# A change to a kernel

A Trainium2 kernel in raw Bass. Each change is traced through the code before it is run; then its result is given, and at the end why.

## The inputs

The reference program's inputs, by name, type and shape:

~~~text
L0_attn_x: float32 [4, 512, 256]
L0_attn_Wx: float32 [512, 256]
L0_attn_Wz: float32 [512, 256]
L0_attn_WB: float32 [8192, 256]
L0_attn_WC: float32 [8192, 256]
L0_attn_Wdt: float32 [64, 256]
L0_attn_Wlam: float32 [64, 256]
L0_attn_Wth: float32 [4096, 256]
L0_attn_A_log: float32 [64]
L0_attn_Bn_w: float32 [128]
L0_attn_Cn_w: float32 [128]
L0_attn_B_bias: float32 [64, 128]
L0_attn_C_bias: float32 [64, 128]
L0_attn_Wout: float32 [256, 512]
L0_ffn_Wr: float32 [64, 256]
L0_ffn_Wg: float32 [64, 256, 96]
L0_ffn_Wu: float32 [64, 256, 96]
L0_ffn_Wd: float32 [64, 96, 256]
~~~

## The kernel

This version passes the check below. Parts that the changes do not touch are left out, as marked.

~~~python
from contextlib import ExitStack, nullcontext
import numpy as np
import concourse.bass as bass
from concourse import mybir
F32 = mybir.dt.float32
F32R = mybir.dt.float32r
I32, U32 = mybir.dt.int32, mybir.dt.uint32
ALU = mybir.AluOpType
ACT = mybir.ActivationFunctionType
AX_X = mybir.AxisListType.X
P = 128
BATCH, SEQ, D = 4, 512, 256
SG = 2
KD = D // P
NE, NI, TOPK = 64, 96, 8
TT = SEQ // P
RT = SG * TT
NH2 = BATCH // SG
NBK = 2 * NE
NXG, NWD, NYS = 3, 4, 3
NI2 = 2 * NI
SLOTS = NBK * P
NH, HP, NS = 64, 8, 128
NP = NH // 2
CL = 64
NC = SEQ // CL
# ... lines 27 to 31 left out
BCW, THW = 4 * KD * P, KD * P
# ... lines 33 to 36 left out
class Signal:
    def __init__(self, every, ctx, nc, name, ahead=0, unit=1):
        self.sem, self.first, self.unit = ctx.enter_context(nc.semaphore(name)), 1 + ahead, unit
        every.append(self)
    def at(self, n):
        return n * self.unit + self.first
def split_matmul(e, dst, pairs, start, stop):
    n, c, ins = len(pairs) * 3, 0, None
# ... lines 45 to 50 left out
def build(nc, x_in, w_gu, w_down, w_router, w_att, w_x, w_z, w_dtl, w_dth, a_log, w_out, bias_in, norm_w_in,
          rank_in, ident_in, cst_in, out):
    with ExitStack() as ctx:
        signals = []
        def ev(name, ahead=0):
            return Signal(signals, ctx, nc, name, ahead)
        def arr(name):
            return Signal(signals, ctx, nc, name, unit=16)
        def soft(name):
            return Signal(signals, ctx, nc, name, ahead=-1, unit=16)
        def sb_in(c):
            return lambda name, shape, dt=F32: c.enter_context(nc.sbuf_tensor(name, shape, dt))
        bank = [ctx.enter_context(nc.psum_tensor(f"bank{i}", [P, SEQ], F32)) for i in range(8)]
        sb = sb_in(ctx)
        xs = sb("xs", [P, BATCH, KD, SEQ])
        xn = sb("xn", [P, KD, SEQ + 2])
        xh, xl = sb("xh", [P, KD, SEQ], F32R), sb("xl", [P, KD, SEQ], F32R)
        xc, sq = sb("xc", [P, KD, SEQ]), sb("sq", [P, KD, SEQ])
# ... lines 69 to 71 left out
        ident = sb("ident", [P, P])
# ... lines 73 to 80 stand in the diff
        constant = lambda n: cst[:, CST[n][0]:CST[n][0] + CST[n][1]]
# ... lines 82 to 87 stand in the diff
            std1, rstd1 = sb("std1", [P, TT]), sb("rstd1", [P, TT])
            lmax, wsum, wrec = sb("lmax", [P, RT]), sb("wsum", [P, RT]), sb("wrec", [P, RT])
# ... lines 90 to 101 stand in the diff
            wd = [sb(f"wd{i}", [NI, D]) for i in range(NWD)]
# ... lines 103 to 106 left out
            acc = [sb(f"acc{i}", [P, D]) for i in range(2)]
# ... lines 108 to 113 left out
        xd, yd = ([nc.dram_tensor(f"{n}{i}", [SLOTS, D], F32, kind="Internal").ap() for i in range(NH2)] for n in ("xd", "yd"))
        watt_dram = nc.dram_tensor("watt_dram", [NP, P, 2, ATW], F32R, kind="Internal").ap().bitcast(F32)
        attn_ctx = ctx
        sb = sb_in(attn_ctx)
# ... lines 118 to 122 left out
        sqt = sb("sqt", [P, 2, SEQ])
# ... lines 124 to 130 stand in the diff
        st = sb("st", [P, 32 * NC])
        ysb = sb("ysb", [P, TT, DIN])
        decay_t = sb("decay_t", [P, NC, NP, 2])
        dt_bc, al_bc = ([sb(f"{n}{i}", [P, SEQ]) for i in range(2)] for n in ("dt_bc", "al_bc"))
# ... lines 135 to 141 stand in the diff
        wdtl_sb = xbc[2][:, 0, 0:KD * 2 * NH].rearrange("p (k n) -> p k n", k=KD)
        wdth_sb = xbc[2][:, 1, 0:KD * NH].rearrange("p (k n) -> p k n", k=KD)
        neg_a = sb("neg_a", [NH, 1])
        bias = sb("bias", [P, NP, 4])
        norm_w = sb("norm_w", [P, 4])
        stdr = decay_t[0:8, :, :, :].rearrange("p k q a -> p (k q a)")
# ... lines 148 to 153 stand in the diff
        afr = ths
        dth = rot[0][0:NH, 0, :]
        alpha = rot[0][0:NH, 1, :]
# ... lines 157 to 167 left out
        row_dram = nc.dram_tensor("row_dram", [NP, 2, ROWW], F32, kind="Internal").ap()
        rr_dram = [nc.dram_tensor(f"rr_dram{i}", [8, SEQ], F32, kind="Internal").ap() for i in range(2)]
        a_const, a_x = arr("a_const"), arr("a_x")
        a_wgu, a_out = arr("a_wgu"), arr("a_out")
        a_zf, a_sc = [arr(f"a_zf{i}") for i in range(NH2)], [soft(f"a_sc{i}") for i in range(NH2)]
        a_xg, a_wd, a_ys = ([arr(f"{n}{i}") for i in range(c)] for n, c in (("a_xg", NXG), ("a_wd", NWD), ("a_ys", NYS)))
        a_yk = [soft(f"a_yk{i}") for i in range(TOPK)]
        e_init, e_phase = ev("e_init"), ev("e_phase")
        e_mean, e_xc, e_sq, e_var, e_std, e_rstd, e_xn, e_xh, e_xl = (
            ev(n) for n in "e_mean e_xc e_sq e_var e_std e_rstd e_xn e_xh e_xl".split())
        e_lg, e_sub, e_ex, e_chain, e_mask, e_rank, e_tc, e_row = (
            ev(n) for n in "e_lg e_sub e_ex e_chain e_mask e_rank e_tc e_row".split())
        e_idx, e_owner, e_w8, e_xtT, e_xt = (ev(n) for n in "e_idx e_owner e_w8 e_xtT e_xt".split())
        e_xgT, e_xe, e_gu, e_sl, e_hh, e_hTm, e_hT, e_dn, e_ys = (
            ev(n) for n in "e_xgT e_xe e_gu e_sl e_hh e_hTm e_hT e_dn e_ys".split())
        e_cm, e_aT = ev("e_cm"), ev("e_aT")
        e_xo = ev("e_xo")
        def end_phase(e, n):
            e.drain().then_inc(e_phase.sem, 1)
            e.wait_ge(e_phase.sem, e_phase.at(5 * (n + 1)))
            e.nop(nofuse=True)
        def stream(s):
            if isinstance(s, int):
                return lambda k: xs[:, s, k, :]
            return lambda k: xs[:, bass.ds(s, 1), k, :].rearrange("p a t -> p (a t)")
# ... lines 193 to 195 left out
        def layernorm_pe(e, r, streams):
            runs = [(r + i, x) + LN_TILES[i] for i, x in enumerate(streams)]
            for r, x, xc, sq, xn, h, l, std, rstd, mb, vb in runs:
                for k in range(KD):
                    ins = e.matmul(mb[:, :], mean_w[:, :], x(k), start=k == 0, stop=k == KD - 1)
                ins.then_inc(e_mean.sem, 1)
            for r, x, xc, sq, xn, h, l, std, rstd, mb, vb in runs:
                e.wait_ge(e_sq.sem, e_sq.at(r + 1))
                for t in range(TT):
                    for k in range(KD):
                        ins = e.matmul(vb[:, t:t + 1], sq[:, k, t * P:(t + 1) * P], mean_w[:, 0:1], start=k == 0, stop=k == KD - 1)
                ins.then_inc(e_var.sem, 1)
            for r, x, xc, sq, xn, h, l, std, rstd, mb, vb in runs:
                e.wait_ge(e_rstd.sem, e_rstd.at(r + 1))
                for t in range(TT):
                    ins = e.matmul(mb[:, t * P:(t + 1) * P], rstd[:, t:t + 1].to_broadcast([P, P]), ident[:, :], start=True, stop=True)
                ins.then_inc(e_rb.sem, 1)
        def layernorm_dve(e, r, streams, b=None):
            runs = [(r + i, x) + LN_TILES[i] for i, x in enumerate(streams)]
            for r, x, xc, sq, xn, h, l, std, rstd, mb, vb in runs:
                e.wait_ge(e_mean.sem, e_mean.at(r + 1))
                for k in range(KD):
                    ins = e.tensor_tensor(xc[:, k, :], x(k), mb[:, :], ALU.subtract)
                ins.then_inc(e_xc.sem, 1)
            for r, x, xc, sq, xn, h, l, std, rstd, mb, vb in runs:
                e.wait_ge(e_std.sem, e_std.at(r + 1))
                e.reciprocal(rstd[:, :], std[:, :]).then_inc(e_rstd.sem, 1)
            for r, x, xc, sq, xn, h, l, std, rstd, mb, vb in runs:
                e.wait_ge(e_rb.sem, e_rb.at(r + 1))
                for k in range(KD):
                    e.tensor_tensor(xn[:, k, 0:SEQ], xc[:, k, :], mb[:, :], ALU.mult).then_inc(e_xn.sem, 1)
            for r, x, xc, sq, xn, h, l, std, rstd, mb, vb in runs if b is not None else ():
                for k in range(KD):
                    e.wait_ge(e_xh.sem, e_xh.at(KD * b + k + 1))
                    e.tensor_tensor(l[:, k, :], xn[:, k, 0:SEQ], h[:, k, :].bitcast(F32), ALU.subtract).then_inc(e_xl.sem, 1)
        def layernorm_act(e, r, streams, b=None):
            runs = [(r + i, x) + LN_TILES[i] for i, x in enumerate(streams)]
            for r, x, xc, sq, xn, h, l, std, rstd, mb, vb in runs:
                e.wait_ge(e_xc.sem, e_xc.at(r + 1))
                e.activation(sq[:, :, :], xc[:, :, :], ACT.Square).then_inc(e_sq.sem, 1)
            for r, x, xc, sq, xn, h, l, std, rstd, mb, vb in runs:
                e.wait_ge(e_var.sem, e_var.at(r + 1))
                e.activation(std[:, :], vb[:, 0:TT], ACT.Sqrt, bias=eps_ln[:, 0:1]).then_inc(e_std.sem, 1)
            for r, x, xc, sq, xn, h, l, std, rstd, mb, vb in runs if b is not None else ():
                for k in range(KD):
                    e.wait_ge(e_xn.sem, e_xn.at(KD * r + k + 1))
                    e.activation(h[:, k, :], xn[:, k, 0:SEQ], ACT.Copy).then_inc(e_xh.sem, 1)
# ... lines 243 to 245 left out
        xtb = [bank[6], bank[7], bank[2], bank[3]]
        xTb, gub, hTb, dnb, aTb = bank[0:2], bank[2:4], bank[4], bank[5:7], bank[7]
        half_streams = lambda h: [stream(h * SG + s) for s in range(SG)]
        per_half = lambda a, h, n: a[:, h * n:h * n + n] if isinstance(h, int) else a[:, bass.ds(h * n, n)]
        def route_pe(e, g, h, r):
            e.wait_ge(e_xt.sem, e_xt.at(4 * g))
            e.wait_ge(e_owner.sem, e_owner.at(g))
            layernorm_pe(e, r, half_streams(h))
            for s in range(SG):
                x = (xn, xn1)[s]
                e.wait_ge(e_xn.sem, e_xn.at(KD * (r + s + 1)))
                for t in range(TT):
                    for k in range(KD):
                        ins = e.matmul(lgb[:, (s * TT + t) * NE:(s * TT + t + 1) * NE], x[:, k, t * P:(t + 1) * P], wr_sb[:, k, :],
                                       start=k == 0, stop=k == KD - 1)
                ins.then_inc(e_lg.sem, 1)
            for p in range(4):
                x = (xn, xn1)[p // 2]
                for t in range(2):
                    for k in range(KD):
                        c = (p % 2) * 2 + t
                        ins = e.transpose(xtb[p][:, (t * KD + k) * P:(t * KD + k + 1) * P], x[:, k, c * P:(c + 1) * P], ident[:, :])
                ins.then_inc(e_xtT.sem, 1)
            e.wait_ge(e_mask.sem, e_mask.at(g + 1))
            e.matmul(rkb[:, :], before[:, :], chosen[:, :, :].rearrange("p t n -> p (t n)"), start=True, stop=False, skip_group_check=True)
            for t in range(RT - 1):
                n = RT - 1 - t
                e.matmul(rkb[:, (t + 1) * NE:].rearrange("p (t n) -> p t n", n=NE), every[:, :],
                         chosen[:, t, :].unsqueeze(1).to_broadcast([P, n, NE]), start=False, stop=t == RT - 2, skip_group_check=True)
            for t in range(RT):
                ins = e.matmul(cntb, every[:, :], chosen[:, t, :], start=t == 0, stop=t == RT - 1)
            ins.then_inc(e_rank.sem, 1)
            e.wait_ge(e_tc.sem, e_tc.at(g + 1))
            e.transpose(rowb, ecol[:, 0:1], ident[:, :]).then_inc(e_row.sem, 1)
        def route_act(e, g, h, r):
            layernorm_act(e, r, half_streams(h))
            e.wait_ge(e_sub.sem, e_sub.at(g + 1))
# ... lines 283 to 289 stand in the diff
                ins.then_inc(e_chain.sem, 1)
# ... lines 291 to 298 left out
            e.wait_ge(e_lg.sem, e_lg.at(SG * (g + 1)))
# ... lines 300 to 335 left out
            e.scalar_tensor_tensor(per_half(idx, h, RT * TOPK), slot[:, :], 4.0, fourth[:, :], ALU.mult, ALU.add).then_inc(e_idx.sem, 1)
            step(e.tensor_scalar(past[:, :], cumb[:, :], col[:, 0:1], None, ALU.is_le))
            e.tensor_reduce(ecol[:, :], past[:, :], AX_X, ALU.add).then_inc(e_tc.sem, 1)
            for k in range(TOPK):
# ... lines 340 to 342 left out
                if k == 0:
                    e.wait_ge(e_row.sem, e_row.at(g + 1))
                    e.tensor_scalar(per_half(owner, h, NBK), rowb, float(NE - 1), None, ALU.min).then_inc(e_owner.sem, 1)
            e.nop(nofuse=True).then_inc(e_w8.sem, 1)
# ... lines 347 to 352 stand in the diff
                e.wait_ge(e_idx.sem, e_idx.at(g + 1))
                e.wait_ge(e_xt.sem, e_xt.at(4 * (g + 1)))
                e.wait_ge(a_zf[h].sem, a_zf[h].at(8))
            for k in range(TOPK):
# ... lines 357 to 375 stand in the diff
                if u >= 2:
                    e.wait_ge(e_aT.sem, e_aT.at(u - 1))
                e.tensor_scalar(acc[u % 2][:, :], yk[:, k, :], w, None, ALU.mult).then_inc(e_cm.sem, 1)
            else:
# ... lines 380 to 393 stand in the diff
        def blocks_pe(e, c):
# ... lines 395 to 415 left out
            def h_in_rows(n):
                e.wait_ge(e_hh.sem, e_hh.at(B + n + 1))
                e.wait_ge(e_hT.sem, e_hT.at(B + n))
                e.transpose(hTb[0:NI, 0:P], hh[n % 2][:, :], ident[:, :]).then_inc(e_hTm.sem, 1)
            def down(n):
# ... lines 421 to 424 left out
                e.matmul(dnb[n % 2][:, 0:D], hT[n % 2][:, :], wd[n % NWD][:, :], start=True, stop=True).then_inc(e_dn.sem, 1)
            e.wait_ge(e_w8.sem, e_w8.at(NH2 * (c + 1)))
            e.wait_ge(e_xt.sem, e_xt.at(4 * NH2 * (c + 1)))
# ... lines 428 to 444 left out
        def blocks_act(e, c):
            B = c * LB
            def feature_rows(n):
# ... lines 448 to 450 left out
                e.activation(xgT[n % 2][:, :, :].rearrange("p k c -> p (k c)"), xTb[n % 2][:, 0:D], ACT.Copy).then_inc(e_xe.sem, 1)
# ... lines 452 to 459 left out
        def blocks_dve(e, c):
            B = c * LB
            def hidden(n):
# ... lines 463 to 465 left out
                e.tensor_tensor(hh[n % 2][:, :], sg[n % 2][:, :], gub[n % 2][:, NI:NI2], ALU.mult).then_inc(e_hh.sem, 1)
# ... lines 467 to 471 left out
            def y_out(n):
                e.wait_ge(e_dn.sem, e_dn.at(B + n + 1))
                f = (B + n) // 4
                if n % 4 == 0:
                    e.wait_ge(a_ys[f % NYS].sem, a_ys[f % NYS].at(f // NYS))
                e.tensor_copy(ys[f % NYS][:, n % 4, :], dnb[n % 2][:, 0:D]).then_inc(e_ys.sem, 1)
# ... lines 478 to 494 left out
        def blocks_sp(e, c):
            B = c * LB
            def owners(n):
                e.load(sp_regs, owner[0:1, n:n + 4])
                return [e.snap(v, min_val=0, max_val=NE - 1) for v in sp_regs]
            def load_x(q):
                h, m, r = q // (NBK // 4), q % (NBK // 4), B // 4 + q
                if m == 0:
                    e.wait_ge(a_sc[h].sem, a_sc[h].at(RT * TOPK * (c + 1)))
                if r >= NXG:
                    e.wait_ge(e_xgT.sem, e_xgT.at(4 * (r - NXG + 1)))
                e.dma_start(xg[r % NXG][:, :, :].rearrange("p b d -> p (b d)"), by_four(xd[h], m)).then_inc(a_xg[r % NXG].sem, 16)
            def load_down(n, v):
                if B + n >= NWD:
                    e.wait_ge(e_dn.sem, e_dn.at(B + n - NWD + 1))
                e.dma_start(wd[n % NWD][:, :], w_down[bass.ds(v, 1), :, :].rearrange("a i d -> (a i) d")).then_inc(a_wd[n % NWD].sem, 16)
            def store_y(q):
                h, m, r = q // (NBK // 4), q % (NBK // 4), B // 4 + q
                e.wait_ge(e_ys.sem, e_ys.at(4 * (r + 1)))
                e.dma_start(by_four(yd[h], m), ys[r % NYS][:, :, :].rearrange("p b d -> p (b d)")).then_inc(a_ys[r % NYS].sem, 16)
            e.wait_ge(a_zf[1].sem, a_zf[1].at(8))
            e.wait_ge(e_owner.sem, e_owner.at(NH2 * (c + 1)))
# ... lines 517 to 519 left out
            if c == 0:
                e.wait_ge(e_w8.sem, e_w8.at(NH2))
            load_x(0)
            load_x(1)
            for n in range(LB + 4):
# ... lines 525 to 529 left out
                    store_y(n // 4 - 1)
# ... lines 531 to 562 stand in the diff
                e.dma_start(wgu[:, n], w_gu[:, n]).then_inc(a_wgu.sem, 16)
# ... lines 564 to 569 stand in the diff
                dst = xd[h].rearrange("(p b) d -> p (b d)", p=P)[:, i * n * D:(i + 1) * n * D]
                src = xg[2][:, 0:w, :].rearrange("p a d -> p (a d)").unsqueeze(1).to_broadcast([P, n // w, w * D])
                e.dma_start(dst.rearrange("p (b d) -> p b d", d=w * D), src).then_inc(a_zf[h].sem, 16)
# ... lines 573 to 588 left out
        e_S, e_sm, e_H, e_Y, e_yev = ev("e_S", 1), ev("e_sm"), ev("e_H", 2), ev("e_Y", 3), ev("e_yev")
# ... lines 590 to 599 left out
        def prep_pe(e, b, r):
            def inner(t):
                for k in range(KD):
                    ins = e.matmul(xbanks[t][:, :], xn[:, k, t * P:(t + 1) * P], wx_sb[:, k, :], start=k == 0, stop=k == KD - 1)
                ins.then_inc(e_p2.sem, 1)
            e.wait_ge(a_aw.sem, a_aw.at(6 * (b + 1)))
            for k in range(KD):
                ins = e.matmul(W[0][0:NH, :], wdth_sb[:, k, :], xn[:, k, 0:SEQ], start=k == 0, stop=k == KD - 1)
            for s in range(2):
                for t in range(TT):
                    for k in range(KD):
                        ins = e.matmul(W[1 + s][:, t * P:(t + 1) * P], xn[:, k, t * P + s:(t + 1) * P + s], wdtl_sb[:, k, :],
                                       start=k == 0, stop=k == KD - 1)
            ins.then_inc(e_p1.sem, 1)
            e.wait_ge(e_xl.sem, e_xl.at(KD * (b + 1)))
            A_pe(e, b * NP, 0, None if is_first(b) else (b - 1) * (NP // 2) + 1)
            inner(0)
            inner(1)
            ss_pe(e, b * NP, 0)
            A_pe(e, b * NP + 1, 1, None if is_first(b) else (b - 1) * (NP // 2) + 1)
            e.wait_ge(e_pd.sem, e_pd.at(b * PREP_STEPS + 3))
            inner(2)
            inner(3)
            ss_pe(e, b * NP + 1, 1)
            e.wait_ge(e_p4.sem, e_p4.at(b + 1))
            e.nop(nofuse=True)
            for k in range(NC):
                ins = e.matmul(W[2][CL:P, k * CL:(k + 1) * CL], dect[:, k * CL:(k + 1) * CL], ident[0:NH, 0:NH],
                               start=True, stop=True)
            ins.then_inc(e_p5.sem, 1)
            A_pe(e, b * NP + 2, 2, None if is_first(b) else (b - 1) * (NP // 2) + 2)
# ... lines 631 to 882 left out
        def A_dve(e, m, types):
            for ty in types:
                e.wait_ge(e_X.sem, e_X.at(4 * m + 2 * ty + 2))
                e.wait_ge(e_ssm.sem, e_ssm.at(2 * (m - 1) + ty + 1))
                e.tensor_tensor(sqs[:, ty, :], XBANK[1][:, :], sqt[:, ty, :], ALU.add).then_inc(e_sqs.sem, 1)
# ... lines 888 to 896 left out
        def R_sp(e, gm, par, cnt):
# ... lines 898 to 909 left out
            for a in range(2):
                src = rr_dram[par].rearrange("(g a) t -> a g t", a=2)[a:a + 1]
                e.dma_start(rr_bc[par][CL * a:CL * a + CL, :, :], src.to_broadcast([CL, 4, SEQ])).then_inc(a_rr[par].sem, 16)
        def F_dve1(e, n, j, cnt):
# ... lines 914 to 917 left out
            for ty, dst in ((0, e_xb), (1, e_xcc)):
                r = rr_bc[par][:, (j % 2) * 2 + ty, :]
                both = xbc[j][:, 2 * ty:2 * ty + 2, :]
                e.tensor_tensor(both, both, r.unsqueeze(1).to_broadcast([P, 2, SEQ]), ALU.mult).then_inc(dst.sem, 1)
        def F_dve2(e, n, j, cnt):
# ... lines 923 to 925 left out
            e.tensor_tensor_scan(dk, constant("shift_mask"), al_bc[j % 2][:, :], 0.0, ALU.add, ALU.mult).then_inc(e_D.sem, 1)
# ... lines 927 to 930 left out
            e.scalar_tensor_tensor(xwp[p2][:, :].rearrange("p (c w) -> p c w", w=PW), dend, constant("last_row"),
                                             x1p[j][:, :].rearrange("p (c w) -> p c w", w=PW), ALU.add, ALU.mult).then_inc(e_xw.sem, 1)
# ... lines 933 to 953 left out
        e_own, e_Dp = ev("e_own"), ev("e_Dp")
        def own_pool(e, n, q):
            blocks = lambda a: a.rearrange("p (c w) -> p c w", w=CL)
# ... lines 957 to 963 stand in the diff
            e.tensor_tensor(dks[j % 2], dks[j % 2], own, ALU.add).then_inc(e_Dp.sem, 1)
        def XP_act(e, n, j, q):
            e.wait_ge(e_Y.sem, e_Y.at(n - 3))
            for dst, src in ((x1p, x1),):
# ... lines 968 to 974 stand in the diff
# ... lines 975 to 993 left out
        def K_act(e, p, j):
            for eo in range(2):
                e.wait_ge(e_bte.sem, e_bte.at(2 * p + eo + 1))
                e.wait_ge(e_S.sem, e_S.at(p))
                e.activation(btr[:, eo, :], W[1 + eo][:, :], ACT.Copy).then_inc(e_bt.sem, 1)
# ... lines 999 to 1020 left out
# ... lines 1021 to 1029 stand in the diff
        def Y1_pe(e, p, j, yev):
# ... lines 1031 to 1047 left out
        def Y_dve(e, p, q4, n, nfr_done):
# ... lines 1049 to 1055 left out
            e.tensor_tensor(y4(ytmp), y4(YB[CL:P, :]), dec, ALU.mult).then_inc(e_ym.sem, 1)
# ... lines 1057 to 1099 left out
        def turn_act(e, b, it, first, last):
            N, Q, NB = b * NP + it * UN, it * UN, NP // UN
            for j in range(UN):
# ... lines 1103 to 1108 stand in the diff
                    XP_act(e, n + 1, j + 1, q + 1)
# ... lines 1110 to 1122 left out
        def turn_pool(e, b, it, first, last):
            N, Q, NB = b * NP + it * UN, it * UN, NP // UN
            for j in range(UN):
# ... lines 1126 to 1131 stand in the diff
                if is_first(b) and not last:
                    wb_split_pool(e, q + 4, j, it * 2 + j // 2 + 2)
# ... lines 1134 to 1137 left out
        def turn_dve(e, b, it, first, last):
            N, Q, NB = b * NP + it * UN, it * UN, NP // UN
            for j in range(UN):
# ... lines 1141 to 1158 left out
                if K:
# ... lines 1160 to 1165 stand in the diff
                    if last and j >= 2:
                        F_dve3(e, n, j, q, [1])
                    K_dve2(e, p, jp, b * NB + it + (j > 0))
# ... lines 1169 to 1223 left out
        def pairs_act(e, b):
# ... lines 1225 to 1237 left out
            z_act(e, b, 2)
# ... lines 1239 to 1244 stand in the diff
                    th_split_pool(e, i, i, None)
# ... lines 1246 to 1299 left out
        def tail_pe(e, b):
            e.wait_ge(e_sz.sem, e_sz.at(KI * (b + 1)))
            e.wait_ge(e_yev.sem, e_yev.at((b + 1) * (NP // UN)))
            for f in range(KI):
# ... lines 1304 to 1309 stand in the diff
                    ins = e.matmul(bank[4 + m][:, :], wo_sb[:, f, m * P:(m + 1) * P], gated[:, f, :], start=f == 0, stop=f == KI - 1)
                ins.then_inc(e_o.sem, 1)
        def tail_dve(e, b, s):
            e.wait_ge(e_Y.sem, e_Y.at((b + 1) * NP))
            for f in range(KI):
# ... lines 1315 to 1325 stand in the diff
            for v in signals[n::5]:
                if v.first:
                    e.sem_inc(v.sem, v.first)
        @block.tensor
        def _(e):
# ... lines 1331 to 1333 left out
            e.wait_ge(e_init.sem, e_init.at(3))
# ... lines 1335 to 1350 stand in the diff
            e.wait_ge(a_const.sem, a_const.at(NCONST))
            e.activation(before[:, :], rank_raw[:, 0:P], ACT.Copy)
            e.activation(every[:, :], rank_raw[:, P:2 * P], ACT.Copy)
            e.activation(col[:, :], rank_raw[:, 2 * P:], ACT.Copy).then_inc(e_init.sem, 1)
# ... lines 1355 to 1368 stand in the diff
            e.memset(mean_w[:, :], 1.0 / D)
# ... lines 1370 to 1372 left out
            e.memset(half_pi[:, :], float(np.pi / 2))
# ... lines 1374 to 1385 stand in the diff
            e.memset(xg[2][:, :, :], 0.0)
            e.memset(top[:, :, :], 0.0).then_inc(e_init.sem, 1)
# ... lines 1388 to 1403 stand in the diff
            sp_regs.extend(e.alloc_register(f"sp_owner{i}") for i in range(4))
            e.dma_start(rank_raw[:, :], rank_in).then_inc(a_const.sem, 16)
            e.dma_start(ident[:, :], ident_in).then_inc(a_const.sem, 16)
            e.dma_start(wr_sb[:, :, :], w_router).then_inc(a_const.sem, 16)
            e.dma_start(cst[:, :], cst_in).then_inc(a_const.sem, 16)
            for s in range(BATCH):
                e.dma_start(xs[:, s], seq_of(x_in, s)).then_inc(a_x.sem, 16)
            e.wait_ge(e_init.sem, e_init.at(3))
# ... lines 1412 to 1430 stand in the diff
    x = a["L0_attn_x"].transpose(0, 2, 1).reshape(BATCH, KD, P, SEQ).transpose(0, 2, 1, 3)
    gate_up = np.concatenate([a["L0_ffn_Wg"], a["L0_ffn_Wu"]], axis=2)
# ... lines 1433 to 1440 left out
    bias = np.concatenate([per_row(a["L0_attn_B_bias"]), per_row(a["L0_attn_C_bias"])], axis=2)
    nw = np.concatenate([np.tile(a[w].reshape(NS // 2, 2), (2, 1)) for w in ("L0_attn_Bn_w", "L0_attn_Cn_w")], axis=1)
# ... lines 1443 to 1452 stand in the diff
    arrays = {
# ... lines 1454 to 1482 left out
~~~

## The check

Each version is built for the chip and then run in the instruction-level simulator with its race detector on. The run must end, and the outputs must be finite and agree with the reference within bounds. A version can fail by a data race, a semaphore race, a deadlock, NaN or inf, wrong values, a read of memory that it has not written, or a refusal by the build. The simulator fills memory that was never written with NaN and refuses most reads of bytes that still belong to an earlier tile.

## Change 1, to the kernel above

~~~diff
--- before.py
+++ after.py
@@ -73,8 +73,8 @@
         wr_sb = sb("wr_sb", [P, KD, NE])
         CST = {}
         at_col = 0
-        for n, w in (("shift_mask", SEQ), ("diag_mask", SEQ), ("last_row", 1), ("head_mask", 32 * (NC - 1)),
-                     ("chunk_mask", P), ("one_hot", P + 6)):
+        for n, w in (("shift_mask", SEQ), ("diag_mask", CL), ("last_row", 1), ("head_mask", 4),
+                     ("chunk_mask", 2), ("one_hot", P + 6)):
             CST[n] = (at_col, w)
             at_col += w
         cst = sb("cst", [P, at_col])
@@ -82,6 +82,11 @@
         one_hot = constant("one_hot")
         before, every = sb("before", [P, P], F32R), sb("every", [P, P], F32R)
         col = sb("col", [P, 2])
+        idx = sb("idx", [P, NH2 * RT * TOPK], U32)
+        w8 = sb("w8", [P, NH2 * RT, TOPK])
+        owner = sb("owner", [1, NH2 * NBK], I32)
+        keep = sb("keep", [P, RT, D])
+        ic = [sb(f"ic{i}", [P, 1], U32) for i in range(2)]
         with ExitStack() as ffn_ctx:
             sb = sb_in(ffn_ctx)
             wgu = sb("wgu", [P, NE, KD, NI2])
@@ -90,12 +95,9 @@
             top, slot8 = sb("top", [P, RT, TOPK]), sb("slot8", [P, RT, TOPK])
             nblk, cumb, base, past = (sb(n, [P, NE]) for n in ("nblk", "cumb", "base", "past"))
             ecol = sb("ecol", [P, 1])
-            idx = sb("idx", [P, NH2 * RT * TOPK], U32)
-            w8 = sb("w8", [P, NH2 * RT, TOPK])
-            owner = sb("owner", [1, NH2 * NBK], I32)
-            xt = sb("xt", [P, NH2 * RT, D])
-            yk = xt[:, 0:RT, :]
-            rank_raw = xt[:, RT:, :].rearrange("p t d -> p (t d)")[:, 0:2 * P + 2]
+            xt = [keep, sb("xt1", [P, RT, D])]
+            yk = keep
+            rank_raw = xt[1][:, :, :].rearrange("p t d -> p (t d)")[:, 0:2 * P + 2]
             xg = [xh[:, :, :].bitcast(F32).rearrange("p k (b d) -> p (k b) d", d=D), xl[:, :, :].bitcast(F32).rearrange("p k (b d) -> p (k b) d", d=D),
                   sb("xg2", [P, 4, D])]
             slot, nth, fourth = (sb(n, [P, RT * TOPK]) for n in ("slot", "nth", "fourth"))
@@ -124,7 +126,7 @@
         sqs = sb("sqs", [P, 2, SEQ])
         btr = sb("btr", [P, 2, SEQ])
         x1 = sb("x1", [P, NH, TT, HP])
-        rho, cinv = sb("rho", [P, NH, TT]), sb("cinv", [P, TT, NH])
+        rho = sb("rho", [P, NH, TT])
         x1p = [sb(f"x1p{i}", [P, P]) for i in range(4)]
         xwp = [sb(f"xwp{i}", [P, P]) for i in range(2)]
         st_in = bank[7][:, 256:512]
@@ -135,7 +137,9 @@
         end_bc = [sb(f"end_bc{i}", [P, 32 * NC]) for i in range(4)]
         rr_bc = [sb(f"rr_bc{i}", [P, 4, SEQ]) for i in range(2)]
         wb, th = ([sb(f"{n}{i}", [P, 2, w], F32R) for i in range(2)] for n, w in (("wb", BCW), ("th", THW)))
-        wb_raw, th_raw = sb("wb_raw", [P, BCW]), sb("th_raw", [P, THW])
+        wb_raw, th_raw = keep[:, 0:4, :].rearrange("p t d -> p (t d)"), sb("th_raw", [P, D])
+        acc4, ykq = keep[:, 4:8, :], sb("ykq", [P, D])
+        stage = [ykq, th_raw]
         wx_sb = xbc[3][:, 0:KD, :]
         wz_sb = xbc[0][:, 0:KD, :]
         wo_sb = xbc[0][:, KD:, :].rearrange("p a b -> p (a b)").rearrange("p (f m) -> p f m", f=KI)
@@ -148,6 +152,7 @@
         rc_in, rc = sb("rc_in", [P, 32]), sb("rc", [P, 32])
         dks = [xc[:, i, :] for i in range(2)]
         m1, own = sq[:, 0, :], sq[:, 1, :]
+        cinv = sq[:, 0, 0:TT * NH].rearrange("p (t n) -> p t n", t=TT)
         one, cum = sb("one", [P, 1]), sb("cum", [P, SEQ])
         ones = one[:, :].to_broadcast([P, SEQ])
         ytmp = cum[0:CL, :]
@@ -283,7 +288,7 @@
             e.activation(ex[:, :, :], lg[:, :, :], ACT.Exp).then_inc(e_ex.sem, 1)
             for p in range(4):
                 e.wait_ge(e_xtT.sem, e_xtT.at(4 * g + p + 1))
-                e.activation(per_half(xt, h * 4 + p, 2).rearrange("p t d -> p (t d)"), xtb[p][:, :], ACT.Copy).then_inc(e_xt.sem, 1)
+                e.activation(xt[h][:, 2 * p:2 * p + 2, :].rearrange("p t d -> p (t d)"), xtb[p][:, :], ACT.Copy).then_inc(e_xt.sem, 1)
         def route_dve(e, g, h, r):
             n = [0]
             def step(ins, alone=False):
@@ -347,6 +352,7 @@
             assert n[0] <= CHAIN
             for _ in range(CHAIN - n[0]):
                 e.sem_inc(e_chain.sem, 1)
+        GI = {0: 0, 2: 1, 3: 2}
         def scatter_pool(e, g, t):
             h = g % NH2
             if t == 0:
@@ -357,19 +363,19 @@
                 c = (h * RT + t) * TOPK + k
                 if h == 1:
                     e.wait_ge(e_hh.sem, e_hh.at((g - 1) * NBK + (t * TOPK + k) * 7 // 4))
-                e.indirect_dma_start(xd[h], bass.IndirectOffsetOnAxis(idx[:, c:c + 1], 0), xt[:, h * RT + t, :], None).then_inc(a_sc[h].sem, 16)
+                e.indirect_dma_start(xd[h], bass.IndirectOffsetOnAxis(idx[:, c:c + 1], 0), xt[h][:, t, :], None).then_inc(a_sc[h].sem, 16)
         def gather_pool(e, g, t):
-            h = g % NH2
+            h, v = g % NH2, GI[g]
             if t == 0:
                 for i in range(NYS):
                     e.wait_ge(a_ys[i].sem, a_ys[i].at((NBK // 4 * (g + 1) - i + NYS - 1) // NYS))
                 e.wait_ge(a_sc[0].sem, a_sc[0].at(RT * TOPK * (g // NH2 + 1)))
             for k in range(TOPK):
                 c = (h * RT + t) * TOPK + k
-                e.wait_ge(e_cm.sem, e_cm.at((g * RT + t - 1) * TOPK + k + 1 if g + t else 0))
+                e.wait_ge(e_cm.sem, e_cm.at((v * RT + t - 1) * TOPK + k + 1 if v + t else 0))
                 e.indirect_dma_start(yk[:, k, :], None, yd[h], bass.IndirectOffsetOnAxis(idx[:, c:c + 1], 0)).then_inc(a_yk[k].sem, 16)
         def combine_dve(e, g, t, k):
-            h, u = g % NH2, g * RT + t
+            h, u = g % NH2, GI[g] * RT + t
             w = w8[:, h * RT + t, k:k + 1]
             e.wait_ge(a_yk[k].sem, a_yk[k].at(u + 1))
             if k == 0:
@@ -380,14 +386,14 @@
                 e.wait_ge(e_cm.sem, e_cm.at(u * TOPK + k))
                 e.scalar_tensor_tensor(acc[u % 2][:, :], yk[:, k, :], w, acc[u % 2][:, :], ALU.mult, ALU.add).then_inc(e_cm.sem, 1)
         def token_pe(e, g, t):
-            u = g * RT + t
+            u = GI[g] * RT + t
             e.wait_ge(e_cm.sem, e_cm.at((u + 1) * TOPK))
             e.wait_ge(e_xo.sem, e_xo.at(u))
             for m in range(KD):
                 ins = e.transpose(aTb[:, m * P:(m + 1) * P], acc[u % 2][:, m * P:(m + 1) * P], ident[:, :])
             ins.then_inc(e_aT.sem, 1)
         def token_dve(e, g, t):
-            u, s, c = g * RT + t, (g % NH2) * SG + t // TT, slice(t % TT * P, t % TT * P + P)
+            u, s, c = GI[g] * RT + t, (g % NH2) * SG + t // TT, slice(t % TT * P, t % TT * P + P)
             e.wait_ge(e_aT.sem, e_aT.at(u + 1))
             e.tensor_tensor(xs[:, s, :, c], xs[:, s, :, c], aTb[:, 0:D].rearrange("p (m c) -> p m c", m=KD), ALU.add).then_inc(e_xo.sem, 1)
         LB = NH2 * NBK
@@ -531,32 +537,35 @@
                 if n % 4 == 0 and n + 8 < LB:
                     load_x(n // 4 + 2)
         def ffn_pe(e, c, r):
-            with e.Fori(0, NH2) as h:
+            for h in range(c, NH2):
                 route_pe(e, h + NH2 * c, h, h * SG + r)
             blocks_pe(e, c)
-            for t in range(RT):
+            for t in range(RT if c else 0):
                 token_pe(e, NH2 * c + 1, t)
         def ffn_act(e, c, r):
-            with e.Fori(0, NH2) as h:
+            for h in range(c, NH2):
                 route_act(e, h + NH2 * c, h, h * SG + r)
             blocks_act(e, c)
         def ffn_dve(e, c, r):
-            with e.Fori(0, NH2) as h:
+            for h in range(c, NH2):
                 route_dve(e, h + NH2 * c, h, h * SG + r)
             blocks_dve(e, c)
-            for t in range(RT):
+            for t in range(RT if c else 0):
                 for k in range(TOPK):
                     combine_dve(e, NH2 * c + 1, t, k)
                 token_dve(e, NH2 * c + 1, t)
         def ffn_pool(e, c):
-            for t in range(RT):
+            for t in range(RT if c == 0 else 0):
                 scatter_pool(e, NH2 * c, t)
             for t in range(RT):
                 scatter_pool(e, NH2 * c + 1, t)
             for t in range(RT):
                 gather_pool(e, NH2 * c, t)
-            for t in range(RT):
+            for t in range(RT if c else 0):
                 gather_pool(e, NH2 * c + 1, t)
+            if c == 0:
+                for i in range(NYS):
+                    e.wait_ge(a_ys[i].sem, a_ys[i].at((NBK // 4 * NH2 - i + NYS - 1) // NYS))
         def ffn_sp(e, c):
             for i in range(4):
                 n = slice(i * NE // 4, (i + 1) * NE // 4)
@@ -564,6 +573,51 @@
             if c == 0:
                 zero_fill_sp(e, 1, 1)
             blocks_sp(e, c)
+        e_gc, e_ic, e_az, e_tk, e_xst = (ev(n) for n in "e_gc e_ic e_az e_tk e_xst".split())
+        a_gk = soft("a_gk")
+        gathers = lambda b: isinstance(b, int)
+        def index_pool(e, n, q, j, first):
+            c = bass.ds(first + q, 1) if not isinstance(first + q, int) else slice(first + q, first + q + 1)
+            e.tensor_copy(ic[j % 2][:, :], idx[:, c]).then_inc(e_ic.sem, 1)
+            e.wait_ge(e_ic.sem, e_ic.at(n + 1))
+            e.nop(nofuse=True)
+        def gather_turn_pool(e, b, n, q, j):
+            e.wait_ge(e_gc.sem, e_gc.at(n))
+            e.nop(nofuse=True)
+            index_pool(e, n, q, j, RT * TOPK + b * NP)
+            e.indirect_dma_start(ykq[:, :], None, yd[1], bass.IndirectOffsetOnAxis(ic[j % 2][:, 0:1], 0)).then_inc(a_gk.sem, 16)
+        def gather_turn_dve(e, b, n, q, it, j):
+            tile = bass.ds(it >> 1, 1) if not isinstance(it, int) else slice(it >> 1, (it >> 1) + 1)
+            w = w8[:, :, :].rearrange("p t k -> p (t k)")
+            c = RT * TOPK + b * NP + q
+            w = w[:, c:c + 1] if isinstance(c, int) else w[:, bass.ds(c, 1)]
+            acc = acc4[:, tile, :].rearrange("p a d -> p (a d)")
+            e.wait_ge(e_az.sem, e_az.at(b + 1))
+            e.wait_ge(a_gk.sem, a_gk.at(n + 1))
+            e.scalar_tensor_tensor(acc, ykq[:, :], w, acc, ALU.mult, ALU.add).then_inc(e_gc.sem, 1)
+        def tokens_pe(e, b):
+            e.wait_ge(e_gc.sem, e_gc.at((b + 1) * NP))
+            for t in range(TT):
+                for m in range(KD):
+                    c = (t % 2 * KD + m) * P
+                    ins = e.transpose(bank[6 + t // 2][:, c:c + P], acc4[:, t, m * P:(m + 1) * P], ident[:, :])
+            ins.then_inc(e_tk.sem, 1)
+        def tokens_dve(e, b):
+            e.wait_ge(e_tk.sem, e_tk.at(b + 1))
+            for i in range(2):
+                x = xs[:, SG + b, :, i * 2 * P:(i + 1) * 2 * P].rearrange("p m (t c) -> p m t c", t=2)
+                e.tensor_tensor(x, x, bank[6 + i][:, :].rearrange("p (t m c) -> p m t c", t=2, m=KD), ALU.add)
+        def stage_act(e, b, n, q, it, j):
+            tile = (b - SG) * TT + (it >> 1)
+            e.wait_ge(a_sc[0].sem, a_sc[0].at(RT * TOPK - 1 + n - SG * NP))
+            e.activation(stage[j % 2][:, :], keep[:, bass.ds(tile, 1), :].rearrange("p a d -> p (a d)"), ACT.Copy).then_inc(e_xst.sem, 1)
+        def scatter_turn_pool(e, b, n, q, j):
+            e.wait_ge(a_sc[0].sem, a_sc[0].at(RT * TOPK - 1 + n - SG * NP))
+            e.nop(nofuse=True)
+            index_pool(e, n, q, j, (b - SG) * NP)
+            e.wait_ge(e_xst.sem, e_xst.at(n - SG * NP + 1))
+            e.nop(nofuse=True)
+            e.indirect_dma_start(xd[0], bass.IndirectOffsetOnAxis(ic[j % 2][:, 0:1], 0), stage[j % 2][:, :], None).then_inc(a_sc[0].sem, 16)
         def zero_fill_sp(e, h, w):
             n = SLOTS // P // 8
             for i in range(8):
@@ -957,7 +1011,7 @@
             r = rho[:, bass.ds(2 * q, 2) if not isinstance(q, int) else slice(2 * q, 2 * q + 2), :].rearrange("p a t -> p (a t)")
             e.wait_ge(e_Dp.sem, e_Dp.at(n))
             e.nop(nofuse=True)
-            e.tensor_tensor(blocks(own), blocks(constant("diag_mask")), r.unsqueeze(2).to_broadcast([P, 2 * TT, CL]), ALU.mult).then_inc(e_own.sem, 1)
+            e.tensor_tensor(blocks(own), constant("diag_mask").unsqueeze(1).to_broadcast([P, 2 * TT, CL]), r.unsqueeze(2).to_broadcast([P, 2 * TT, CL]), ALU.mult).then_inc(e_own.sem, 1)
         def D_pool(e, n, j):
             e.wait_ge(e_own.sem, e_own.at(n + 1))
             e.wait_ge(e_xw.sem, e_xw.at(n + 1))
@@ -968,7 +1022,7 @@
                 v = src[:, bass.ds(2 * q, 2) if not isinstance(q, int) else slice(2 * q, 2 * q + 2), :, :]
                 for k in range(2):
                     o = dst[j % 4][:, :].rearrange("p (c k d) -> p c k d", c=2 * TT, k=2)[:, :, k, :]
-                    in_chunk = constant("chunk_mask")[:, k * HP:k * HP + 1]
+                    in_chunk = constant("chunk_mask")[:, k:k + 1]
                     ins = e.activation(o, v.rearrange("p a t d -> p (a t) d"), ACT.Copy, scale=in_chunk)
             ins.then_inc(e_xp.sem, 1)
         def K1_pe(e, p, j, with_F, with_T):
@@ -1021,9 +1075,9 @@
         def K_dve2(e, p, j, cnt):
             e.wait_ge(e_S.sem, e_S.at(p + 1))
             e.wait_ge(e_Y.sem, e_Y.at(p))
-            v = lambda a: a.rearrange("p (c k) -> p c k", k=NC)[:, :, 1:NC]
+            v = lambda a: a.rearrange("p (c d k) -> p c d k", d=HP, k=NC)[:, :, :, 1:NC]
             e.tensor_tensor(v(st_in), v(W[3][:, 0:256]),
-                                      constant("head_mask").rearrange("p (c k) -> p c k", k=NC - 1), ALU.mult).then_inc(e_sm.sem, 1)
+                                      constant("head_mask").unsqueeze(2).unsqueeze(3).to_broadcast([P, 4, HP, NC - 1]), ALU.mult).then_inc(e_sm.sem, 1)
             e.wait_ge(e_sm.sem, e_sm.at(p + 1))
             e.wait_ge(a_end[j % 4].sem, a_end[j % 4].at(2 * cnt))
             e.tensor_tensor_scan(st[:, :], end_bc[j % 4][:, :], st_in, 0.0, ALU.mult, ALU.add).then_inc(e_H.sem, 1)
@@ -1103,6 +1157,8 @@
                 n, q, p, jp = N + j, Q + j, N + j - 1, (j - 1) % UN
                 T, A, SS, RG, K = in_turn(j, first, last)
                 gm = b * (NP // 2) + it * 2 + j // 2
+                if not gathers(b):
+                    stage_act(e, b, n, q, it, j)
                 if A:
                     A_act(e, n + 3, j + 3, [0])
                 if T:
@@ -1126,6 +1182,10 @@
                 n, q, p, jp = N + j, Q + j, N + j - 1, (j - 1) % UN
                 T, A, SS, RG, K = in_turn(j, first, last)
                 gm = b * (NP // 2) + it * 2 + j // 2
+                if gathers(b):
+                    gather_turn_pool(e, b, n, q, j)
+                else:
+                    scatter_turn_pool(e, b, n, q, j)
                 D_pool(e, n, j)
                 if T:
                     own_pool(e, n + 1, q + 1)
@@ -1160,6 +1220,8 @@
                     K_dve1(e, p, jp)
                 if RG:
                     R_dve(e, gm + 1)
+                if gathers(b):
+                    gather_turn_dve(e, b, n, q, it, j)
                 if not early:
                     F_dve3(e, n, j, q, [0])
                 if K:
@@ -1239,6 +1301,8 @@
             z_act(e, b, 3)
         def pairs_pool(e, b):
             N, NB, G = b * NP, NP // UN, b * (NP // 2)
+            if gathers(b):
+                e.memset(acc4, 0.0).then_inc(e_az.sem, 1)
             if is_first(b):
                 for i in range(2):
                     wb_split_pool(e, i, i, None)
@@ -1304,6 +1368,8 @@
                 for t in range(TT):
                     ins = e.transpose(bank[f][:, t * P:(t + 1) * P], ysb[:, t, f * P:(f + 1) * P], ident[:, :])
                 ins.then_inc(e_yT.sem, 1)
+            if gathers(b):
+                tokens_pe(e, b)
             e.wait_ge(e_gt.sem, e_gt.at(KI * (b + 1)))
             for m in range(KD):
                 for f in range(KI):
@@ -1315,11 +1381,14 @@
                 e.wait_ge(e_sz.sem, e_sz.at(KI * b + f + 1))
                 e.wait_ge(e_yT.sem, e_yT.at(KI * b + f + 1))
                 e.tensor_tensor(gated[:, f, :], silu_z[f], bank[f][:, :], ALU.mult).then_inc(e_gt.sem, 1)
+            if gathers(b):
+                tokens_dve(e, b)
             for m in range(KD):
                 e.wait_ge(e_o.sem, e_o.at(KD * b + m + 1))
                 e.tensor_tensor(stream(s)(m), stream(s)(m), bank[4 + m][:, :], ALU.add)
         NCONST = 4
         LNF = NH2 * SG
+        ln_run = lambda scan: LNF if scan < SG else LNF + SG
         seq_of = lambda a, n: a[n:n + 1, :, :, :].rearrange("a p k t -> (a p) k t")
         block = ctx.enter_context(nc.Block())
         def start_signals(e, n):
@@ -1335,16 +1404,19 @@
             e.wait_ge(a_x.sem, a_x.at(BATCH))
             ffn_pe(e, 0, 0)
             end_phase(e, 0)
-            for first in (True, False):
-                with (nullcontext(0) if first else e.Fori(1, BATCH)) as b:
-                    layernorm_pe(e, b + LNF, [stream(b)])
-                    e.wait_ge(e_xn.sem, e_xn.at(KD * (b + LNF + 1)))
-                    prep_pe(e, b, b + LNF)
+            for scan in range(SG + 1):
+                if scan == SG:
+                    route_pe(e, NH2, 0, LNF + SG)
+                    end_phase(e, SG + 1)
+                with (nullcontext(scan) if scan < SG else e.Fori(SG, BATCH)) as b:
+                    layernorm_pe(e, b + ln_run(scan), [stream(b)])
+                    e.wait_ge(e_xn.sem, e_xn.at(KD * (b + ln_run(scan) + 1)))
+                    prep_pe(e, b, b + ln_run(scan))
                     pairs_pe(e, b)
                     tail_pe(e, b)
-                    end_phase(e, b + 1)
+                    end_phase(e, b + 1 + scan // SG)
             ffn_pe(e, 1, LNF + BATCH)
-            end_phase(e, BATCH + 1)
+            end_phase(e, BATCH + 2)
         @block.scalar
         def _(e):
             start_signals(e, 1)
@@ -1355,14 +1427,17 @@
             e.wait_ge(e_init.sem, e_init.at(3))
             ffn_act(e, 0, 0)
             end_phase(e, 0)
-            for first in (True, False):
-                with (nullcontext(0) if first else e.Fori(1, BATCH)) as b:
-                    layernorm_act(e, b + LNF, [stream(b)], b)
+            for scan in range(SG + 1):
+                if scan == SG:
+                    route_act(e, NH2, 0, LNF + SG)
+                    end_phase(e, SG + 1)
+                with (nullcontext(scan) if scan < SG else e.Fori(SG, BATCH)) as b:
+                    layernorm_act(e, b + ln_run(scan), [stream(b)], b)
                     prep_act(e, b)
                     pairs_act(e, b)
-                    end_phase(e, b + 1)
+                    end_phase(e, b + 1 + scan // SG)
             ffn_act(e, 1, LNF + BATCH)
-            end_phase(e, BATCH + 1)
+            end_phase(e, BATCH + 2)
         @block.gpsimd
         def _(e):
             start_signals(e, 2)
@@ -1374,12 +1449,14 @@
             e.memset(eps_ln[:, :], EPS_LN).then_inc(e_init.sem, 1)
             ffn_pool(e, 0)
             end_phase(e, 0)
-            for first in (True, False):
-                with (nullcontext(0) if first else e.Fori(1, BATCH)) as b:
+            for scan in range(SG + 1):
+                if scan == SG:
+                    end_phase(e, SG + 1)
+                with (nullcontext(scan) if scan < SG else e.Fori(SG, BATCH)) as b:
                     pairs_pool(e, b)
-                    end_phase(e, b + 1)
+                    end_phase(e, b + 1 + scan // SG)
             ffn_pool(e, 1)
-            end_phase(e, BATCH + 1)
+            end_phase(e, BATCH + 2)
         @block.vector
         def _(e):
             start_signals(e, 3)
@@ -1388,16 +1465,19 @@
             e.wait_ge(e_init.sem, e_init.at(3))
             ffn_dve(e, 0, 0)
             end_phase(e, 0)
-            for first in (True, False):
-                with (nullcontext(0) if first else e.Fori(1, BATCH)) as b:
-                    layernorm_dve(e, b + LNF, [stream(b)], b)
+            for scan in range(SG + 1):
+                if scan == SG:
+                    route_dve(e, NH2, 0, LNF + SG)
+                    end_phase(e, SG + 1)
+                with (nullcontext(scan) if scan < SG else e.Fori(SG, BATCH)) as b:
+                    layernorm_dve(e, b + ln_run(scan), [stream(b)], b)
                     e.wait_ge(a_aw.sem, a_aw.at(6 * (b + 1)))
                     prep_dve(e, b)
                     pairs_dve(e, b)
                     tail_dve(e, b, b)
-                    end_phase(e, b + 1)
+                    end_phase(e, b + 1 + scan // SG)
             ffn_dve(e, 1, LNF + BATCH)
-            end_phase(e, BATCH + 1)
+            end_phase(e, BATCH + 2)
         @block.sync
         def _(e):
             start_signals(e, 4)
@@ -1412,19 +1492,21 @@
             zero_fill_sp(e, 0, 4)
             ffn_sp(e, 0)
             end_phase(e, 0)
-            for first in (True, False):
-                with (nullcontext(0) if first else e.Fori(1, BATCH)) as b:
+            for scan in range(SG + 1):
+                if scan == SG:
+                    end_phase(e, SG + 1)
+                with (nullcontext(scan) if scan < SG else e.Fori(SG, BATCH)) as b:
                     attn_load_sp(e, b)
                     early_sp(e, b)
                     prep_sp(e, b)
                     pairs_sp(e, b)
-                    end_phase(e, b + 1)
+                    end_phase(e, b + 1 + scan // SG)
             ffn_sp(e, 1)
             for s in range(BATCH):
-                e.wait_ge(e_xo.sem, e_xo.at(NH2 * RT + (s // SG * SG + SG) * TT))
+                e.wait_ge(e_xo.sem, e_xo.at(RT + (s // SG * SG + SG) * TT))
                 e.dma_start(seq_of(out, s), xs[:, s]).then_inc(a_out.sem, 16)
             e.wait_ge(a_out.sem, a_out.at(BATCH))
-            end_phase(e, BATCH + 1)
+            end_phase(e, BATCH + 2)
 def feature_major(w):
     return np.ascontiguousarray(w.reshape(-1, P, w.shape[1]).transpose(1, 0, 2))
 def arrays_of(a):
@@ -1443,10 +1525,10 @@
     by_parity = lambda v: v.reshape(NP, 2, -1).transpose(1, 0, 2).reshape(NH, -1)
     t = np.arange(SEQ) % CL
     shift = (t[None] == p[:, None] % CL + 1).astype(np.float32)
-    diag = (t[None] == p[:, None] % CL).astype(np.float32)
+    diag = (t[None, :CL] == p[:, None] % CL).astype(np.float32)
     last = (p % CL == CL - 1).astype(np.float32)[:, None]
-    head = (p[:, None, None, None, None] // CL == np.arange(2)[None, None, :, None, None]) * np.ones((P, 2, 2, HP, NC - 1))
-    chunk = (p[:, None, None, None] // CL == np.arange(2)[None, None, :, None]) * np.ones((P, 2 * TT, 2, HP))
+    head = p[:, None] // CL == np.tile(np.arange(2), 2)[None]
+    chunk = p[:, None] // CL == np.arange(2)[None]
     one_hot = np.zeros((P, P + 6))
     one_hot[p, 6 + p // CL] = 1.0
     cst = np.concatenate([v.reshape(P, -1) for v in (shift, diag, last, head, chunk, one_hot)], axis=1)
~~~

### Trace

1. The diff in order.
   - `cst` narrows: `diag_mask` CL, `head_mask` 4, `chunk_mask` 2.
   - `idx`, `w8`, `owner`, `keep`, `ic` become long-lived; `xt=[keep, xt1]`, `yk=keep`, `rank_raw` lies in xt1.
   - `cinv` moves onto `sq[:,0]`. `wb_raw=keep[:,0:4]`, `acc4=keep[:,4:8]`, `stage=[ykq, th_raw]`.
   - `route_act` writes `xt[h]`; `GI` renumbers gathers 0, 2, 3.
   - `ffn_*` loops over `range(c, NH2)`; half 1 of c=0 is not combined there.
   - New per-turn gather (scans 0, 1) and scatter (scans 2, 3), on `e_gc, e_ic, e_az, e_tk, e_xst, a_gk, a_sc[0]`.
   - Mask operands are broadcast.
   - `tokens_pe`/`tokens_dve` use banks 6 and 7.
   - Main loops: scans 0 and 1 static, then a route, then Fori(2, 4); phases and the output wait are renumbered. The host masks match.

2. Space. Long-lived growth is keep 8 KiB, w8 and idx 0.5 KiB each, owner 1 KiB, ykq 1 KiB. It is offset by wb_raw 4 KiB, cinv 1 KiB and 794 fp32 columns of `cst`, about 3.1 KiB. The net is near 3 KiB in the attention part; the absolute total cannot be formed.

3. Masks. `head` becomes `np.tile(arange(2), 2)` = 0,1,0,1 over c = 2a+head, equal to the old order. `v(st_in)` is [P,4,8,7] and the operand is broadcast to the same shape, with three free dims. `diag` repeats every 64 columns, so its broadcast is equal. `chunk_mask[:, k:k+1]` gives column k. All are plain reads, legal on VectorE, GpSimd and ScalarE.

4. Phases. Ends are 0, 1, 2, then `SG + 1` = 3, then b+2 = 4, 5, then 6, on all five engines. `e_phase.at(5*(n+1))` fits each.

5. Layernorm runs: FFN 0..3, scans 0, 1 are 4, 5, the mid route is `LNF + SG` = 6, 7, scans 2, 3 with `ln_run`=6 are 8, 9, and the last route h=1 is 2+8 = 10, 11. There is no gap. Routes have g = 0, 1, 2, 3, so `e_w8.at(4)` and `e_xt.at(16)` are reached.

6. Combine counts. With GI, u runs 0..7, 8..15, 16..23. `a_yk[k].at(u+1)` sees one gather per u. The output waits are e_xo 8+8 = 16 for s=0,1 and 24 for s=2,3, which match the three token groups.

7. Gather turns. n = 0..63. c = 64+32b+q, tile q//8 = `it >> 1`. Scan 0 treats t=0..3 of half 1, so sequence 2, and `tokens_dve` adds to `xs[:, SG+b]`. Can `ykq` be overwritten early? Gather n waits `e_gc.at(n)`, signalled by combine n-1, which itself waited `a_gk.at(n)`. One gather is in flight. That also protects `ic[j % 2]` and the accumulation chain. `e_az` orders the memset. The yd[1] stores are covered by the new `a_ys` waits at the end of `ffn_pool(0)`.

8. Could those gathers deadlock? Pool at turn n needs combine n-1, which sits in DVE turn n-1; Pool has finished turn n-1 by then. Nothing printed makes DVE turn n-1 need Pool turn n.

9. `tokens_pe` fills all 512 columns of banks 6 and 7, and `st_in` is `bank[7][:, 256:512]`, whose k=0 columns `K_dve2` does not write. Are they reset in every scan? The lines are left out. Likewise left out are `is_first`, the readers of `cinv` against `m1`, and whether `one`, `bias`, `norm_w` are reloaded after the mid route uses overlapping FFN tiles. No printed line shows a fault there.

10. Scatter turns. With m = n-64, indices are c = m (0..63) and staging tile (b-2)*4 + (it>>1) = m//8. Sources in `keep` were written by the mid route and closed by phase 3. After 64 more scatters `a_sc[0]` reaches 128*16, which gather g=2 and `load_x` wait for as totals.

11. Stage reuse. `stage_act` m rewrites `stage[j % 2]`, last read by scatter m-2. Its guard is `a_sc[0].at(RT*TOPK - 1 + m)`, value 16*(63+m), as `soft` has first=0. Phase 0 left 16*64. m=0: 1008 is already exceeded. m=1: 1024 is also met. m=2: 1040, one new scatter's worth. m=30: 1488. m=63: 2016. If scatters finish strictly one after another, 16*(63+m) means scatters 0..m-2 are complete, which is what reuse needs.

12. Can two scatters be in flight at that wait? Scatter m-1 is issued after `at(63 + m - 1)`, which only asks for scatters 0..m-3. So at stage m both m-2 and m-1 may be outstanding. For m=2, scatter 0 and scatter 1 are both posting to one semaphore with base 1024; the wait for 1040 may be met by scatter 1's sixteen increments, or by a mixture, with scatter 0 unfinished. `e_xst` only shows that staging was done, and nothing waits for scatter 0 before scatter 1 is issued.

13. Does queue order close this? The Trainium skill's DMA page says each of 16 engines posts its own +1, that two DMAs in flight sharing a semaphore can meet a wait early, and that one semaphore per in-flight slot is needed. It also says DMAs on one queue are not ordered in completion. So ScalarE may overwrite `stage[0]` while scatter 0 reads it, and Pool may overwrite `ic[0]` likewise. The printed slot counters elsewhere are split: `a_yk[k]`, `a_xg[i]`, `a_wd[i]`, `a_ys[i]`. The shared `a_sc` itself is waited for at totals in gather and load_x. Here a partial total is waited for with two DMAs outstanding.

14. Forecast. Numbering, mapping and masks hold. The fault shown by printed lines is the two-deep use of `a_sc[0]`: a wait that increments of different DMAs can meet. It arises at m=2 and in nearly every later scatter turn, before any final value is compared. It would be reported first as a semaphore race, unless the detector takes one software queue's completions as ordered. The left-out resets of step 9 add a smaller risk of wrong values.

Verdict before the run: it fails with a semaphore race (chance of passing: 40 in 100).

### Result

The version failed with a semaphore race.

~~~text
SemaphoreRace: Activation (I-23753) waits for semaphore $106 a_sc0 >= 1040, which can be met by Pool (I-27773) (incremented it to 1040) and also by Pool (I-27813) (incremented it to 1056): on hardware the wait may pass after either.
~~~

## Trying a fix

Step 12 found this fault: in `stage_act`, `a_sc0 >= 1040` is the m=2 wait, and the two Pool increments, to 1040 and 1056, fit scatters 0 and 1, in flight together. Scatters have to be serialized on this counter. Waiting in `scatter_turn_pool` for every earlier scatter does so and keeps two staging buffers.

~~~diff
--- before.py
+++ after.py
@@ -613,5 +613,5 @@
             e.activation(stage[j % 2][:, :], keep[:, bass.ds(tile, 1), :].rearrange("p a d -> p (a d)"), ACT.Copy).then_inc(e_xst.sem, 1)
         def scatter_turn_pool(e, b, n, q, j):
-            e.wait_ge(a_sc[0].sem, a_sc[0].at(RT * TOPK - 1 + n - SG * NP))
+            e.wait_ge(a_sc[0].sem, a_sc[0].at(RT * TOPK + n - SG * NP))
             e.nop(nofuse=True)
             index_pool(e, n, q, j, (b - SG) * NP)
~~~

Scatter m now starts only after 16*(64+m), when all earlier ones have landed. ScalarE's unchanged 16*(63+m) then means scatters 0..m-2, and scatter m-1's increments come after those counted. Totals stay at 2048, no space is added, and Pool's new wait depends only on its own earlier DMA, so no deadlock cycle appears. The remaining risk is in left-out lines: bank 7's reset, other uses of `th_raw`, and constants after the mid route. Chance of passing: 69 in 100.

The patched version passed the check.

The run confirms that waiting for all earlier scatters removes the race and brings no deadlock or wrong value; the patched version was not run on a chip. It cures the fault but orders more than reuse needs: scatter m-2 would be enough, one counter per staging buffer. Given up is the overlap of two scatters; staging m may still overlap scatter m-1. The forecast's remaining risks were guesses at left-out lines, and the check met none of them.

## Why change 1 failed

The deciding rule is in the Trainium skill's DMA page: the engines of a DMA finish independently, so two DMAs in flight on one semaphore can fill a wait for a partial count. Before the change, the printed waits on `a_sc[0]`, in `gather_pool` and `load_x`, asked only for totals.

A chip could be harmed by the mixture that step 12 names: engines that are ahead post their increments of both scatters and fill the count, while an engine that is behind still reads `stage[0]` for scatter 0. ScalarE then overwrites it, sending wrong rows to `xd[0]` (not run). Sixteen increments of scatter 1 alone would not do it, since each engine's increment lands only after that engine's earlier writes, scatter 0's increment among them.

The trace in hindsight. Steps 11 to 13 decided it, and they hold: the value 16*(63+m), the looser guard of scatter m-1, and the rule on a shared semaphore. Step 9 rested on left-out lines; the patched version touches none of the code that it names and passes, so its doubts about bank resets and reloads did not come true in the check. Step 14's doubt, whether the detector takes one software queue's completions as ordered, is settled for this wait: it does not take the increments of the two scatters as ordered. The possible overwrite of `ic[0]` in step 13 has the same cause and is closed by the same patched wait, which stands before `index_pool`; no message names it.

To carry over. When a semaphore shared by several DMAs is waited on at a running count instead of a final total, look at each DMA that the count leaves out. Its increments must be ordered after the wait, or after the increments that the wait counts; otherwise they can meet the wait in place of a counted one. One semaphore per buffer in flight is another way out.
